# A change to a kernel

A Trainium2 kernel in raw Bass. Each change is traced through the code before it is run; then its result is given, and at the end why.

## The inputs

From the reference program:

~~~python
kernel_name = 'mk_seq_postln_d1_jaxref_r4_d61c99'
~~~

The reference program's inputs, by name, type and shape:

~~~text
L0_attn_x: float32 [8, 1024, 512]
L0_attn_wq: float32 [512, 512]
L0_attn_wk: float32 [512, 512]
L0_attn_wv: float32 [512, 512]
L0_attn_wout: float32 [512, 512]
L0_attn_lambda_q1: float32 [64]
L0_attn_lambda_q2: float32 [64]
L0_attn_lambda_k1: float32 [64]
L0_attn_lambda_k2: float32 [64]
L0_attn_subln_weight: float32 [128]
L0_ffn_gate_w: float32 [64, 512]
L0_ffn_w1: float32 [64, 352, 512]
L0_ffn_w2: float32 [64, 512, 352]
L0_ffn_w3: float32 [64, 352, 512]
L0_ffn_sw1: float32 [704, 512]
L0_ffn_sw2: float32 [512, 704]
L0_ffn_sw3: float32 [704, 512]
~~~

## The kernel

This version passes the check below. Parts that the changes do not touch are left out, as marked.

~~~python
import itertools
from contextlib import ExitStack
import numpy as np
import concourse.bass as bass
from concourse import mybir
F32 = mybir.dt.float32
F32R = mybir.dt.float32r
BF16 = mybir.dt.bfloat16
I32 = mybir.dt.int32
U32 = mybir.dt.uint32
ALU = mybir.AluOpType
ACT = mybir.ActivationFunctionType
AX = mybir.AxisListType
P = 128
BATCH, SEQ, DIM = 8, 1024, 512
TOKENS = BATCH * SEQ
KD = DIM // P
HALF = 64
SUBS = DIM // HALF
HEADS = SUBS // 2
VD = 2 * HALF
FREQ = HALF // 2
GROUP = P // FREQ
LAMBDA_INIT = 0.8 - 0.6 * float(np.exp(-0.3 * 12))
SCALE = 1.0 / (128**-0.5)
EPS = 1e-5
EXPERTS, TOPK, CAP, INTER = 64, 6, 128, 352
SHARED = 704
CHUNK = 512
DMA = 16
FULL = SHARED // P
REST = SHARED - FULL * P
UNITS = FULL + 1
GROUPS = TOKENS // CHUNK
TT = CHUNK // P
HT = -(-INTER // P)
FRONT = 2
assert REST == HALF
class Stage:
    def __init__(self, nc, name):
        self.nc, self.name, self.stack = nc, name, ExitStack()
    def __enter__(self):
        return self
    def __exit__(self, *error):
        return self.stack.__exit__(*error)
    def sbuf(self, name, shape, dt=F32):
        return self.stack.enter_context(self.nc.sbuf_tensor(f"{self.name}_{name}", shape, dt))
    def psum(self, name, shape, dt=F32):
        return self.stack.enter_context(self.nc.psum_tensor(f"{self.name}_{name}", shape, dt))
    def sem(self, name):
        return self.stack.enter_context(self.nc.semaphore(f"{self.name}_{name}"))
def split_product(nc, out, lhs, rhs, first, last):
    nc.tensor.matmul(out, lhs[0], rhs[0], start=first, stop=False)
    nc.tensor.matmul(out, lhs[0], rhs[1], start=False, stop=False)
    return nc.tensor.matmul(out, lhs[1], rhs[0], start=False, stop=last)
class SharedNet:
    def __init__(self, nc, st, x1_parts, total, sw13_t, sw2_t):
        self.nc, self.x1_parts, self.total, self.sw13_t, self.sw2_t = nc, x1_parts, total, sw13_t, sw2_t
        sizes = {"sw13": 4 * KD * SHARED, "x": 2 * KD * CHUNK, "sw2": 2 * UNITS * DIM, "hi": UNITS * CHUNK, "lo": FULL * CHUNK}
        self.room = st.sbuf("room", [P, sum(sizes.values())], F32R)
        at = dict(zip(sizes, itertools.accumulate(sizes.values(), initial=0)))
        part = {name: self.room[:, at[name] : at[name] + size] for name, size in sizes.items()}
        self.sw13 = [part["sw13"][:, i * 2 * KD * SHARED : (i + 1) * 2 * KD * SHARED].rearrange("p (k n) -> p k n", k=KD) for i in range(2)]
        self.sw2 = [part["sw2"][:, i * UNITS * DIM : (i + 1) * UNITS * DIM].rearrange("p (k n) -> p k n", k=UNITS) for i in range(2)]
# ... lines 65 to 73 left out
        self.silu, self.hid = rest[0:2], rest[2:4]
        self.ps_ab = self.z_buf = None
        self.held, self.shared_w13_in, self.shared_w2_in, self.w13_in, self.w2_in = st.sem("held"), st.sem("shared_w13_in"), st.sem("shared_w2_in"), st.sem("w13_in"), st.sem("w2_in")
        self.split_hi, self.split_lo, self.up_done, self.silu_done = st.sem("split_hi"), st.sem("split_lo"), st.sem("up_done"), st.sem("silu_done")
# ... lines 78 to 80 left out
    def load_x(self, sp, g, i, dst):
        sp.dma_start(
            dst.rearrange("p (t w) -> p t w", t=TT).bitcast(F32),
            self.x1_parts[bass.ds(g * TT, TT)].rearrange("t p w -> p t w")).then_inc(self.xt_in[i], DMA)
    def load_weights(self, sp, step):
        if step < 2:
            sp.dma_start(self.w13_raw, self.sw13_t[:, step * SHARED : (step + 1) * SHARED].rearrange("(k p) n -> p k n", p=P)).then_inc(self.shared_w13_in, DMA)
        elif step == 2:
            sp.dma_start(self.w2_raw, self.sw2_t[0 : 3 * P, :].rearrange("(k p) n -> p k n", p=P)).then_inc(self.shared_w2_in, DMA)
        else:
            sp.dma_start(self.w2_raw[:, 0:2, :], self.sw2_t[3 * P : 5 * P, :].rearrange("(k p) n -> p k n", p=P)).then_inc(self.shared_w2_in, DMA)
            for top in (0, REST):
                sp.dma_start(self.w2_raw[top : top + REST, 2, :], self.sw2_t[FULL * P : SHARED, :]).then_inc(self.shared_w2_in, DMA)
    def weights_of(self, i, step):
        if step < 2:
            return self.sw13[i][:, :, step * SHARED : (step + 1) * SHARED]
        return self.sw2[i][:, 3 * (step - 2) : 3 * (step - 2) + 3, :]
    def weights_high(self, act, step):
        if step < 2:
            act.wait_ge(self.shared_w13_in, DMA * (step + 1))
        else:
            act.wait_ge(self.shared_w2_in, DMA * (1, 4)[step - 2])
        self.nc.scalar.copy(self.weights_of(0, step), self.w13_raw if step < 2 else self.w2_raw).then_inc(self.split_hi, 1)
    def weights_low(self, dve, step):
        dve.wait_ge(self.split_hi, step + 1)
        raw = self.w13_raw if step < 2 else self.w2_raw
        self.nc.vector.tensor_tensor(self.weights_of(1, step), raw, self.weights_of(0, step).bitcast(F32), ALU.subtract).then_inc(self.split_lo, 1)
    def up(self, pe, g, u, mark, xt):
        if u >= 2 and mark != ";":
            pe.wait_ge(self.hid_done, UNITS * g + u + 1)
        parts = xt.rearrange("p (t l c w) -> p t l c w", t=TT, l=2, c=KD)
        tiles = [(0, u), (1, FULL + u)] if u < FULL else [(0, 2 * FULL)]
        for ab, tile in tiles[0:1] if mark == ":" else tiles[1:2] if mark == ";" else tiles:
            for c in range(KD):
                cols = slice(tile * P, tile * P + P)
                last = split_product(self.nc, self.ps_ab[u % 2][:, ab, :], (self.sw13[0][:, c, cols], self.sw13[1][:, c, cols]), (parts[:, :, 0, c, :], parts[:, :, 1, c, :]), c == 0, c == KD - 1)
        if mark != ":":
            last.then_inc(self.up_done, 1)
    def down(self, pe, dst, t, mark):
        toks = slice(t * P, t * P + P)
        half = FULL // 2
        for c in range(half) if mark == ":" else range(half, FULL) if mark == ";" else range(FULL):
            split_product(self.nc, dst, (self.hid_hi[:, c, toks], self.hid_lo[:, c, toks]), (self.sw2[0][:, c, :], self.sw2[1][:, c, :]), c == 0, False)
        if mark == ":":
            return
        self.nc.tensor.matmul(dst, self.hid_hi[:, FULL, toks], self.sw2[0][:, FULL, :], start=False, stop=False)
        self.nc.tensor.matmul(dst, self.hid_hi[:, FULL, toks], self.sw2[1][:, FULL, :], start=False, stop=True).then_inc(self.z_done, 1)
    def pe_piece(self, pe, g, piece):
        if piece[0] == "z":
            t = int(piece[1])
            pe.wait_ge(self.hid_lo_done, UNITS * (g + 1))
            pe.wait_ge(self.split_lo, 4)
            self.down(pe, self.ps_ab[t // 2][:, t % 2, :], t, piece[2:])
        else:
            u = int(piece[0])
            if piece == "0:":
                pe.wait_ge(self.split_lo, 2)
                pe.wait_ge(self.xt_in[0], DMA * (g + 1))
                pe.wait_ge(self.z_read, TT * (g + 1))
            self.up(pe, g, u, piece[1:], self.x_t)
    def act_piece(self, act, g, piece):
        if piece[0] != "z" and piece[1:] != ":":
            self.act_unit(act, g, int(piece[0]))
    def act_unit(self, act, g, u):
        n = UNITS * g + u
        w = P if u < FULL else REST
        act.wait_ge(self.up_done, n + 1 + UNITS)
        act.wait_ge(self.hid_done, n + 1)
        self.nc.scalar.activation(self.silu[u % 2][0:w, :], self.ps_ab[u % 2][0:w, 0, :], ACT.Silu).then_inc(self.silu_done, 1)
        act.wait_ge(self.hid_done, n + 3)
        if u == 0:
            act.wait_ge(self.z_done, TT * (g + 1))
        self.nc.scalar.copy(self.hid_hi[0:w, u, :], self.hid[u % 2][0:w, :]).then_inc(self.hid_hi_done, 1)
    def dve_piece(self, dve, g, piece):
        if piece[-1] == ":":
            return
        if piece[0] == "z":
            t = int(piece[1])
            self.z_copy(dve, g, t, self.ps_ab[t // 2][:, t % 2, :])
        else:
            self.dve_hid(dve, g, int(piece[0]))
            self.dve_hid_low(dve, g, int(piece[0]))
    def z_copy(self, dve, g, t, src):
        dve.wait_ge(self.z_done, TT * g + t + 1 + TT)
        dve.wait_ge(self.z_free, TT * g + t + 1)
        self.nc.vector.tensor_copy(self.z_buf[t][:], src).then_inc(self.z_read, 1)
    def dve_hid(self, dve, g, u):
        dve.wait_ge(self.silu_done, UNITS * g + u + 1)
        if u < FULL:
            self.nc.vector.tensor_tensor(self.hid[u % 2], self.ps_ab[u % 2][:, 1, :], self.silu[u % 2], ALU.mult).then_inc(self.hid_done, 1)
        else:
            self.nc.vector.tensor_tensor(self.hid[u % 2][0:REST, :], self.ps_ab[u % 2][REST:P, 0, :], self.silu[u % 2][0:REST, :], ALU.mult).then_inc(self.hid_done, 1)
    def dve_hid_low(self, dve, g, u):
        low, w = (self.hid_lo[:, u, :], P) if u < FULL else (self.hid_hi[REST:P, u, :], REST)
        dve.wait_ge(self.hid_hi_done, UNITS * g + u + 1)
        self.nc.vector.tensor_tensor(low, self.hid[u % 2][0:w, :], self.hid_hi[0:w, u, :].bitcast(F32), ALU.subtract).then_inc(self.hid_lo_done, 1)
    def add_z(self, pool, g, t):
        pool.wait_ge(self.z_read, TT * g + t + 1 + TT)
        pool.sem_inc(self.held, 1)
        self.nc.gpsimd.dma_start(self.total[bass.ds(g * CHUNK + t * P, P), :], self.z_buf[t][:], accum_op=ALU.add).then_inc(self.z_added, DMA)
def project(nc, x_t, w_qk, w_v, rope_plain, rope_cross, q_parts, k_parts, v_parts):
    x_view = x_t.rearrange("(k p) t -> p k t", p=P)
    with Stage(nc, "proj") as st:
# ... lines 184 to 217 left out
        PAIRS = 2 * SUBS // GROUP
        VT = CHUNK // P
        chunks = 2 * BATCH
        with nc.Block() as block:
            @block.sync
            def _(sp):
                sp.dma_start(x_raw[0][:], x_view[:, :, 0:CHUNK]).then_inc(x_in[0], DMA)
                for name in "qvk":
                    raw, source, _ = weights[name]
                    sp.dma_start(raw, source.rearrange("(k p) n -> p k n", p=P)).then_inc(w_in[name], DMA)
                    if name != "q":
                        i = "vk".index(name)
                        sp.dma_start(plain[i][:], rope_plain[i]).then_inc(tables_in[i], DMA)
                        sp.dma_start(cross[i][:], rope_cross[i]).then_inc(tables_in[i], DMA)
# ... lines 232 to 286 left out
            def _(dve):
# ... lines 288 to 290 left out
                nc.vector.tensor_tensor(x_lo[0][:], x_raw[0][:], x_hi[0][:].bitcast(F32), ALU.subtract).then_inc(x_lo_done, 1)
                for n, name in enumerate("qvk"):
                    raw, _, (high, low) = weights[name]
                    dve.wait_ge(w_hi, n + 1)
                    nc.vector.tensor_tensor(low, raw, high.bitcast(F32), ALU.subtract).then_inc(w_lo, 1)
                def qk_low(c, m):
                    dve.wait_ge(hi_done, PAIRS * c + m + 1)
                    nc.vector.tensor_tensor(out_lo[m % 2][:], turned[m % 2][:], out_hi[m % 2][:].bitcast(F32), ALU.subtract).then_inc(lo_done, 1)
                def v_low(c, m):
                    dve.wait_ge(v_hi_done, VT * c + m + 1)
                    nc.vector.tensor_tensor(v_out[m % 2][:, :, 1, :], ps_v[m % 2][:], v_out[m % 2][:, :, 0, :].bitcast(F32), ALU.subtract).then_inc(v_lo_done, 1)
# ... lines 302 to 358 left out
def attend(nc, sh, q_parts, k_parts, v_parts, x, lambdas, subln, w_out, gate_t, ident_in, before_in, empty_slots, x1, x1_parts, total, slots, load_experts):
    TILES = SEQ // P
    QT = 4
    QUADS = 2 * HEADS
    STEPS = QUADS * QT
    DIFF, TURN, LOW, VALUE, BACK, SQUARE, OUT, GATE, ROUTE, HIT, PLACE, SLOT = 1, 2, 3, 6, 9, 10, 24, 28, 30, 31, 32, 36
    VALUE_TILES = [(0, 1, 2, 3), (4, 5, 6), (7,)]
    HALF_TILES = TILES // 2
    LOADS_QK = 8
    BIG = 1.0e6
    with Stage(nc, "att") as st:
        sizes = [2 * CHUNK] * 2 + [2 * SEQ] * 2 + [TILES * 2 * VD, TILES * CHUNK, TILES * CHUNK] * 2
        ends = list(itertools.accumulate(sizes))
        views = [sh.room[:, end - size : end] for end, size in zip(ends, sizes)]
        q_buf = [views[i].rearrange("p (l c) -> p l c", l=2) for i in range(2)]
        k_buf = [views[2 + i].rearrange("p (l c) -> p l c", l=2) for i in range(2)]
# ... lines 375 to 405 left out
        before = st.sbuf("before", [P, P], BF16)
# ... lines 407 to 442 left out
        over = st.sbuf("over", [P, TOPK])
        first_slot = st.sbuf("first_slot", [P, TOPK])
        slot_f = st.sbuf("slot_f", [P, TOPK])
        slot_sum = st.sbuf("slot_sum", [P, TOPK])
        slot = [st.sbuf(f"slot{i}", [P, TOPK], I32) for i in range(QT)]
        entry = [st.sbuf(f"entry{i}", [P, TOPK, 2]) for i in range(QT)]
        ps_s = [st.psum(f"ps_s{s}", [P, SEQ]) for s in range(2)]
        sh.ps_ab = [bank[:].rearrange("p (a c) -> p a c", a=2) for bank in ps_s]
        sh.z_buf = [wo_raw[:, t, :] for t in range(TT)]
        ps_t = st.psum("ps_t", [P, TILES, P])
        ps_o = st.psum("ps_o", [P, CHUNK])
        ps_m = st.psum("ps_m", [P, 512])
        LOGITS, POS = slice(0, EXPERTS), slice(EXPERTS, 2 * EXPERTS)
        weights_in, lam_loaded, consts_in, pads_out = (st.sem(n) for n in ("weights_in", "lam_loaded", "consts_in", "pads_out"))
        held = st.sem("held")
        before_done = st.sem("before_done")
        weight_step = st.sem("weight_step")
        setup_pool, setup_dve, setup_act = st.sem("setup_pool"), st.sem("setup_dve"), st.sem("setup_act")
        qk_in = [st.sem(f"qk_in{i}") for i in range(2)]
        v_in = [st.sem(f"v_in{i}") for i in range(2)]
        s_done = [st.sem(f"s_done{s}") for s in range(2)]
        max_done = [st.sem(f"max_done{s}") for s in range(2)]
        exp_done = [st.sem(f"exp_done{s}") for s in range(2)]
        inv_done, weight_done, diff_done = st.sem("inv_done"), st.sem("weight_done"), st.sem("diff_done")
        t_done, hi_done, lo_done, rest_done, lo2_done = (st.sem(n) for n in ("t_done", "hi_done", "lo_done", "rest_done", "lo2_done"))
        value_done, out_t_done, back_done, raw_done, square_done = (st.sem(n) for n in ("value_done", "out_t_done", "back_done", "raw_done", "square_done"))
        rms_step, normed_done = st.sem("rms_step"), st.sem("normed_done")
        at_done, at_hi_done, at_lo_done = st.sem("at_done"), st.sem("at_hi_done"), st.sem("at_lo_done")
        x_loaded = [st.sem(f"x_loaded{i}") for i in range(2)]
        y_done, sum_done, stats_done, mv_done = (st.sem(n) for n in ("y_done", "sum_done", "stats_done", "mv_done"))
        ln_step, ln_done, x1_done = st.sem("ln_step"), st.sem("ln_done"), st.sem("x1_done")
        x1_stored = [st.sem(f"x1_stored{i}") for i in range(2)]
        parts_stored = st.sem("parts_stored")
        xt_done, xt_hi_done, xt_lo_done = st.sem("xt_done"), st.sem("xt_hi_done"), st.sem("xt_lo_done")
        gate_done, lmax_done, score_done = st.sem("gate_done"), st.sem("lmax_done"), st.sem("score_done")
        route_step, chosen_done, hit_step, mask_done = (st.sem(n) for n in ("route_step", "chosen_done", "hit_step", "mask_done"))
        pos_done, routed_done, seen_done, hit_pos_done, pos_k_done = (st.sem(n) for n in ("pos_done", "routed_done", "seen_done", "hit_pos_done", "pos_k_done"))
        slot_step, slot_done, token_done, entry_free = (st.sem(n) for n in ("slot_step", "slot_done", "token_done", "entry_free"))
        scattered = [st.sem(f"scattered{i}") for i in range(QT)]
        SETUP_POOL, SETUP_DVE = 6, 8
        ROUTE_STEPS, HIT_STEPS, SLOT_STEPS, RMS_STEPS, LN_STEPS = 4, 3, 4, 4, 3
        SCATTER = DMA * TOPK
        TILES_ALL = TOKENS // P
        LOADS = {2: 0, 4: 1, 5: 2, 7: 3}
        SPLITS = {3: 0, 5: 1, 6: 2, 8: 3}
        PIECES = ["0:", "0;", "1:", "1;", "2:", "2;", "3:", "3;", "4:", "4;", "5", None, "z0", "z1", "z2", "z3"]
        FIRST_PIECE = 7
        PIECE_AT = {FIRST_PIECE + len(PIECES) * g + i: (g, piece) for g in range(FRONT) for i, piece in enumerate(PIECES) if piece}
        X_LOADS = {FIRST_PIECE + len(PIECES) * g + PIECES.index("5") + 1: g + 1 for g in range(FRONT)}
        LAST_TURNS = SLOT - QT + 1
        END = FIRST_PIECE + len(PIECES) * FRONT
        def sp_front(sp, jl):
            if jl == 2:
                sp.wait_ge(t_done, BATCH * STEPS)
                sp.wait_ge(value_done, BATCH * QUADS - 1)
                sp.wait_ge(parts_stored, DMA * (TILES_ALL - GATE // QT + 1))
                sh.load_x(sp, 0, 0, sh.x_t)
            if jl in LOADS:
                step = LOADS[jl]
                if step in (1, 3):
                    sp.wait_ge(sh.split_lo, step)
                sh.load_weights(sp, step)
            if jl in X_LOADS:
                sp.wait_ge(sh.up_done, UNITS * (X_LOADS[jl] + 1))
                sh.load_x(sp, X_LOADS[jl], 0, sh.x_t)
        def pe_front(pe, jl):
            if jl in PIECE_AT:
                sh.pe_piece(pe, *PIECE_AT[jl])
        def act_front(act, jl):
            if jl in SPLITS:
                act.wait_ge(s_done[1], BATCH * STEPS)
                act.wait_ge(value_done, BATCH * QUADS - (1 if SPLITS[jl] < 2 else 0))
                sh.weights_high(act, SPLITS[jl])
            if jl - 1 in PIECE_AT:
                sh.act_piece(act, *PIECE_AT[jl - 1])
        def dve_front(dve, jl):
            if jl in SPLITS:
                sh.weights_low(dve, SPLITS[jl])
            if jl - 1 in PIECE_AT:
                sh.dve_piece(dve, *PIECE_AT[jl - 1])
        def pool_front(pool, g):
            for t in range(TT):
                sh.add_z(pool, g, t)
            pool.wait_ge(sh.z_added, DMA * TT * (g + 1))
            pool.sem_inc(sh.z_free, TT)
        def turns(mode):
            return range(SLOT - QT + 1 if mode == "last" else STEPS)
        def live(mode, jl, lag):
            return jl >= lag if mode == "first" else jl < lag if mode == "last" else True
        def quad(b, jl, lag):
            return QUADS * b + (jl - lag) // QT, (jl - lag) // QT % QUADS
        def tile(b, jl, lag):
            at = (jl - lag) // QT
            return TILES * b + at, at % TILES, TILES // 2 * b + at // 2
        def wait_past(eng, sem, value):
            if not isinstance(value, int) or value > 0:
                eng.wait_ge(sem, value)
        def load_qk(sp, b, q):
            th, h, i = q // HEADS, q % HEADS, q % 2
            own = slice(th * CHUNK, th * CHUNK + CHUNK)
            for s in range(2):
                src = slice((2 * h + s) * FREQ, (2 * h + s + 1) * FREQ)
                for ri in range(2):
                    at = s * HALF + ri * FREQ
                    sp.dma_start(q_buf[i][at : at + FREQ].bitcast(F32), q_parts[b, :, ri, src, own].rearrange("l f t -> f l t")).then_inc(qk_in[i], DMA)
                    sp.dma_start(k_buf[i][at : at + FREQ].bitcast(F32), k_parts[b, :, ri, src, :].rearrange("l f t -> f l t")).then_inc(qk_in[i], DMA)
        def load_v(sp, b, q):
            sp.dma_start(v_buf[q % 2][:].bitcast(F32), v_parts[b, q % HEADS].rearrange("(t p) c -> p t c", p=P)).then_inc(v_in[q % 2], DMA)
# ... lines 551 to 582 left out
        def pe_turns(pe, b, mode):
            for jl in turns(mode):
# ... lines 585 to 600 left out
                if live(mode, jl, TURN):
# ... lines 602 to 604 left out
                    for c in range(TILES):
                        if c == HALF_TILES:
                            wait_past(pe, lo2_done, j)
                        last = nc.tensor.matmul(
                            ps_t[:, c, :], diff[jl % 2][:, c * P : c * P + P], ident[:], is_transpose=True,
                            start=c <= HALF_TILES, stop=c < HALF_TILES or c == TILES - 1)
                    last.then_inc(t_done, 1)
                if piece == BACK % QT and live(mode, jl, BACK):
# ... lines 613 to 617 left out
                i = (jl - VALUE) % QT
                if i < len(VALUE_TILES) and live(mode, jl, VALUE):
                    qn, q = quad(b, jl, VALUE)
                    if i == 0:
# ... lines 622 to 626 left out
                    for c in VALUE_TILES[i]:
                        last = split_product(
                            nc, ps_o[:], (v_buf[q % 2][:, c, 0:VD], v_buf[q % 2][:, c, VD:]),
                            (diff_hi[q % 2][:, c, :], diff_lo[q % 2][:, c, :]), c == 0, c == TILES - 1)
                    if i == len(VALUE_TILES) - 1:
                        last.then_inc(value_done, 1)
                if piece == 0 and live(mode, jl, OUT):
# ... lines 634 to 636 left out
        def pe_scores(pe, b, jl):
# ... lines 638 to 643 left out
            for half in range(2):
                cols = slice(half * CHUNK, half * CHUNK + CHUNK)
                for m, (q_part, k_part) in enumerate(((0, 0), (0, 1), (1, 0))):
                    for s in range(2):
                        rows = slice(s * HALF, s * HALF + HALF)
# ... lines 649 to 651 left out
        def pe_turn_heads(pe, b, jl):
            n, _, _ = tile(b, jl, OUT)
            pe.wait_ge(normed_done, n + 1)
            wait_past(pe, routed_done, n)
            for h in range(HEADS):
                last = nc.tensor.transpose(ps_m[:, h * P : h * P + P], normed[:, h, :], ident[:])
            last.then_inc(at_done, 1)
        def pe_product(pe, b, jl):
            n, _, _ = tile(b, jl, OUT)
            pe.wait_ge(weight_step, 3)
            pe.wait_ge(at_lo_done, n + 1)
            for e in range(KD):
                last = split_product(nc, ps_m[:], (heads_t[0][:, e, :], heads_t[1][:, e, :]), (wo[0][:, e, :], wo[1][:, e, :]), e == 0, e == KD - 1)
            last.then_inc(y_done, 1)
        def pe_turn_x1(pe, b, jl):
            n, k, _ = tile(b, jl, OUT)
            pe.wait_ge(sum_done, n + 1)
            pe.wait_ge(x1_done, n + 1)
            for c in range(KD):
                last = nc.tensor.transpose(ps_m[:, c * P : c * P + P], x1_buf[k % 2][:, c * P : c * P + P], ident[:])
            last.then_inc(xt_done, 1)
# ... lines 673 to 745 left out
        def exp(act, b, jl, s):
            j, i = STEPS * b + jl, jl % 2
            act.wait_ge(max_done[s], j + 1)
            wait_past(act, diff_done, j - 1)
            if s == 0:
                q, t = jl // QT, jl % QT
                wait_past(act, normed_done, TILES * (b - 1) + QT * (q // HEADS) + t + 1)
                total = mass0[:, q // HEADS, t, q % HEADS : q % HEADS + 1]
            else:
                total = mass1[:, i : i + 1]
            nc.scalar.activation(prob[s][i][:], ps_s[s][:], ACT.Exp, bias=neg_max[:, s, i : i + 1], accum_out=total).then_inc(exp_done[s], 1)
        def dve_turns(dve, b, mode):
            for jl in turns(mode):
                piece = jl % QT
                n, k, pair = tile(b, jl, OUT)
                if live(mode, jl, LOW):
                    _, q = quad(b, jl, LOW)
                    t = (jl - LOW) % QT
                    own = (slice(None), slice(0, HALF_TILES), slice(t * P, t * P + P))
                    dve.wait_ge(hi_done, STEPS * b + jl - LOW + 1)
                    nc.vector.tensor_tensor(diff_lo[q % 2][own], ps_t[:, 0:HALF_TILES, :], diff_hi[q % 2][own].bitcast(F32), ALU.subtract).then_inc(lo_done, 1)
# ... lines 767 to 796 left out
                if piece == 0 and live(mode, jl, GATE):
                    read_routed(dve, n - 1, live(mode, jl, PLACE))
                    dve.wait_ge(routed_done, n)
                    nc.vector.tensor_reduce(logit_max[:], routed[:, LOGITS], AX.X, ALU.max, negate=True).then_inc(lmax_done, 1)
                elif piece == 0 and live(mode, jl, PLACE):
                    read_last_positions(dve)
# ... lines 803 to 819 left out
        def dve_route(dve, b, jl, place):
            r, k, _ = tile(b, jl, ROUTE)
            done = ROUTE_STEPS * r
            if place == 0:
# ... lines 824 to 826 left out
                dve.sem_inc(held, 1)
                nc.vector.max(top_val[:], score_exp[:]).then_inc(route_step, 1)
            if place == 1:
                dve.wait_ge(route_step, done + 2)
                dve.sem_inc(held, 1)
                nc.vector.max_index(top_idx[:], top_val[:], score_exp[:]).then_inc(route_step, 1)
                dve.wait_ge(entry_free, r + 1)
                nc.vector.tensor_scalar(entry[k % QT][:, :, 1], top_val[:, 0:TOPK], score_inv[:], None, ALU.mult).then_inc(route_step, 1)
        def dve_hit(dve, b, jl):
            r, _, _ = tile(b, jl, HIT)
            dve.wait_ge(route_step, ROUTE_STEPS * r + 3)
            dve.wait_ge(hit_pos_done, r + 1)
            nc.vector.tensor_tensor(
                hit[:], iota[:].unsqueeze(1).to_broadcast([P, TOPK, EXPERTS]),
                top_idx[:, 0:TOPK].unsqueeze(2).to_broadcast([P, TOPK, EXPERTS]), ALU.is_equal).then_inc(hit_step, 1)
        def read_routed(dve, n, placed):
            dve.wait_ge(gate_done, n + 1)
            wait_past(dve, score_done, n)
            if placed:
                dve.wait_ge(pos_done, n)
                nc.vector.tensor_copy(routed[:], ps_m[:, 0 : 2 * EXPERTS]).then_inc(routed_done, 1)
                see_mask(dve)
            else:
                nc.vector.tensor_copy(routed[:, LOGITS], ps_m[:, LOGITS]).then_inc(routed_done, 1)
        def read_last_positions(dve):
            dve.wait_ge(pos_done, TILES_ALL)
            nc.vector.tensor_copy(routed[:, POS], ps_m[:, POS]).then_inc(routed_done, 1)
            see_mask(dve)
        def see_mask(dve):
            nc.vector.tensor_tensor(mask_seen[:], mask_seen[:], mask[:], ALU.add).then_inc(seen_done, 1)
        def row_max(dve, b, jl, s):
            i = jl % 2
            dve.wait_ge(s_done[s], STEPS * b + jl + 1)
            nc.vector.tensor_reduce(neg_max[:, s, i : i + 1], ps_s[s][:], AX.X, ALU.max, negate=True).then_inc(max_done[s], 1)
        def pool_norm(pool, n, par, t, j):
            pool.wait_ge(exp_done[0], j + 1)
# ... lines 863 to 899 left out
        def pool_hit_pos(pool, n):
            pool.wait_ge(routed_done, n + 2)
            pool.wait_ge(hit_step, HIT_STEPS * (n + 1))
            pool.wait_ge(pos_k_done, n + 1)
            nc.gpsimd.tensor_tensor(hit_pos[:], hit[:], routed[:, POS].unsqueeze(1).to_broadcast([P, TOPK, EXPERTS]), ALU.mult).then_inc(hit_pos_done, 1)
        def pool_choose(pool, n, par):
            pool.wait_ge(route_step, ROUTE_STEPS * n + 3)
            pool.sem_inc(held, 1)
            nc.gpsimd.tensor_copy(chosen[par][:], top_idx[:, 0:TOPK]).then_inc(chosen_done, 1)
            pool.wait_ge(hit_step, HIT_STEPS * n + 1)
            nc.gpsimd.tensor_tensor(hit3[:], hit[:, 0 : TOPK // 2, :], hit[:, TOPK // 2 :, :], ALU.add).then_inc(hit_step, 1)
            pool.wait_ge(hit_step, HIT_STEPS * n + 2)
            nc.gpsimd.tensor_tensor(hit2[:], hit3[:, 0, :], hit3[:, 1, :], ALU.add).then_inc(hit_step, 1)
            pool.wait_ge(hit_step, HIT_STEPS * n + 3)
            pool.wait_ge(seen_done, n + 1)
            nc.gpsimd.tensor_tensor(mask[:], hit2[:], hit3[:, 2, :], ALU.add).then_inc(mask_done, 1)
        def pool_scatter(pool, n, at):
# ... lines 917 to 921 left out
            nc.gpsimd.tensor_scalar(over[:], pos_k[:], float(CAP), BIG, ALU.is_ge, ALU.mult).then_inc(slot_step, 1)
            nc.gpsimd.tensor_scalar(first_slot[:], chosen[par][:], float(CAP), None, ALU.mult).then_inc(slot_step, 1)
            nc.gpsimd.tensor_copy(entry[four][:, :, 0], token[:].to_broadcast([P, TOPK])).then_inc(token_done, 1)
            pool.wait_ge(slot_step, done + 2)
            nc.gpsimd.tensor_tensor(slot_f[:], first_slot[:], pos_k[:], ALU.add).then_inc(slot_step, 1)
            pool.wait_ge(token_done, 2 * n + 1)
            pool.sem_inc(held, 1)
            nc.gpsimd.tensor_scalar(token[:], token[:], float(P), None, ALU.add).then_inc(token_done, 1)
            pool.wait_ge(slot_step, done + 3)
            nc.gpsimd.tensor_tensor(slot_sum[:], slot_f[:], over[:], ALU.add).then_inc(slot_step, 1)
# ... lines 932 to 938 left out
            for c in range(TOPK):
                nc.gpsimd.indirect_dma_start(
                    slots, bass.IndirectOffsetOnAxis(ap=slot[four][:, c : c + 1], axis=0), entry[four][:, c, :], None,
                    bounds_check=EXPERTS * CAP - 1, oob_is_err=False,
                ).then_inc(scattered[four], DMA)
        with nc.Block() as block:
            @block.sync
            def _(sp):
# ... lines 947 to 960 left out
                sp_turns(sp, BATCH, "last")
                for jl in range(LAST_TURNS, END + 1):
                    sp_front(sp, jl)
                sp.wait_ge(sh.split_lo, 4)
# ... lines 965 to 973 left out
            def _(pe):
                pe.sem_inc(sh.up_done, UNITS)
                pe.sem_inc(sh.z_done, TT)
                pe.wait_ge(consts_in, 2 * DMA)
                pe.wait_ge(before_done, 2)
                pe.wait_ge(setup_dve, SETUP_DVE)
                pe_turns(pe, 0, "first")
                with pe.Fori(1, BATCH) as b:
                    pe_turns(pe, b, "steady")
                pe_turns(pe, BATCH, "last")
                for jl in range(LAST_TURNS, END + 1):
                    pe_front(pe, jl)
            @block.scalar
            def _(act):
                act.wait_ge(setup_dve, 2)
                nc.scalar.activation(lam_exp[:], lam_sum[:], ACT.Exp).then_inc(setup_act, 1)
                act_turns(act, 0, "first")
                with act.Fori(1, BATCH) as b:
                    act_turns(act, b, "steady")
                act_turns(act, BATCH, "last")
                for jl in range(LAST_TURNS, END + 1):
                    act_front(act, jl)
            @block.vector
            def _(dve):
# ... lines 998 to 1000 left out
                dve.wait_ge(consts_in, 2 * DMA)
                nc.vector.tensor_scalar(neg_ident[:], ident[:], -1.0, None, ALU.mult).then_inc(before_done, 1)
                nc.vector.tensor_copy(before[:], before_f[:]).then_inc(before_done, 1)
                dve.wait_ge(lam_loaded, DMA)
# ... lines 1005 to 1020 left out
                dve_turns(dve, BATCH, "last")
                for jl in range(LAST_TURNS, END + 1):
                    dve_front(dve, jl)
            @block.gpsimd
            def _(pool):
# ... lines 1026 to 1052 left out
                pool_scatter(pool, TILES_ALL - 1, TILES_ALL - 1)
                for g in range(FRONT):
                    pool_front(pool, g)
def load_first(sp, sh, w13_t, e):
    sp.dma_start(sh.w13_raw, w13_t[e].rearrange("(k p) n -> p k n", p=P)).then_inc(sh.w13_in, DMA)
def load_second(sp, sh, w2_t, e):
    last = INTER - (HT - 1) * P
    sp.dma_start(sh.w2_raw[:, 0 : HT - 1, :], w2_t[e, 0 : (HT - 1) * P, :].rearrange("(k p) n -> p k n", p=P)).then_inc(sh.w2_in, DMA)
    sp.dma_start(sh.w2_raw[0:last, HT - 1, :], w2_t[e, (HT - 1) * P : INTER, :]).then_inc(sh.w2_in, DMA)
def experts(nc, sh, x1, slots, w13_t, w2_t, ident_in, total, out):
    SIX, FOUR, MIXED = 6, 4, 10
    PURE = list(range(FRONT + MIXED + 1, GROUPS))
    LAST = INTER - (HT - 1) * P
    FIN = 3
    assert SIX * MIXED + FOUR == EXPERTS
    with Stage(nc, "exp") as st:
# ... lines 1069 to 1119 left out
        fin_out = [st.sem(f"fin_out{i}") for i in range(2)]
        PLAN6 = [["0:", "0;", "1:"], ["1;", "2:", "2;"], ["3:", "3;", "4"], ["5", "z0:", "z0;"], ["z1:", "z1;", "z2:"], ["z2;", "z3:", "z3;"]]
        PLAN4 = [["0:", "0;", "1"], ["2", "3", "4"], ["5", "z0", "z1"], ["z2", "z3:", "z3;"]]
        FINISH = {g: list(range(5 * q, 5 * q + 5)) for q, g in enumerate(PURE)}
        def of_g(g):
            return (SIX * g - SIX * FRONT, SIX // 2 * g - SIX // 2 * FRONT)
        def load_w13(sp, e):
            load_first(sp, sh, w13_t, e)
        def load_w2(sp, e):
            load_second(sp, sh, w2_t, e)
        def w13_high(act, e):
            act.wait_ge(w13_in, DMA * (e + 1))
            nc.scalar.copy(w13[0], w13_raw).then_inc(w13_hi_done, 1)
        def w2_high(act, e):
            act.wait_ge(w2_in, 2 * DMA * (e + 1))
            nc.scalar.copy(w2[0][:, 0 : HT - 1, :], w2_raw[:, 0 : HT - 1, :])
            nc.scalar.copy(w2[0][0:LAST, HT - 1, :], w2_raw[0:LAST, HT - 1, :]).then_inc(w2_hi_done, 1)
        def w13_low(dve, e):
            dve.wait_ge(w13_hi_done, e + 1)
            nc.vector.tensor_tensor(w13[1], w13_raw, w13[0].bitcast(F32), ALU.subtract).then_inc(w13_lo_done, 1)
        def w2_low(dve, e):
            dve.wait_ge(w2_hi_done, e + 1)
            full, rest = (slice(0, P), slice(0, HT - 1)), (slice(0, LAST), HT - 1)
            nc.vector.tensor_tensor(w2[1][full], w2_raw[full], w2[0][full].bitcast(F32), ALU.subtract)
            nc.vector.tensor_tensor(w2[1][rest], w2_raw[rest], w2[0][rest].bitcast(F32), ALU.subtract).then_inc(w2_lo_done, 1)
        def sp_group(sp, g, plan, final):
            for r in range(len(plan)):
                e = of_g(g)[0] + r
                if r == len(plan) - 1:
                    sp.wait_ge(up_done, UNITS * (g + 2))
                    sp.sem_inc(held, 1)
                    sh.load_x(sp, g + 1, 0, x_t[0])
                if not (final and r == len(plan) - 1):
                    sp.wait_ge(w2_lo_done, e + 1)
                    load_w2(sp, e + 1)
                if not (final and r >= len(plan) - 2):
                    sp.wait_ge(w13_lo_done, e + 2)
                    load_w13(sp, e + 2)
        def sp_pure(sp, g):
            q = g - PURE[0]
            if q == 0:
                sp.wait_ge(ey_done, EXPERTS + 1)
            if g + 1 < GROUPS:
                sp.wait_ge(up_done, UNITS * (g + 1))
                sh.load_x(sp, g + 1, (q + 1) % 2, x_t[(q + 1) % 2])
            if q == 0:
                sp.wait_ge(added, DMA * EXPERTS)
            for f in FINISH[g]:
                load_rows(sp, f)
        def load_rows(sp, f):
            if f >= FIN:
                sp.wait_ge(fin_normed, f - FIN + 1)
            sp.wait_ge(z_added, DMA * TT * (f + 1))
            sp.dma_start(fin[f % FIN], total[f * CHUNK : (f + 1) * CHUNK, :].rearrange("(p t) d -> p t d", t=TT)).then_inc(fin_in[f % FIN], DMA)
        def pe_group(pe, g, plan):
            for r in range(len(plan)):
                e, i, pair = of_g(g)[0] + r, r % 2, of_g(g)[1] + r // 2
                pe.wait_ge(gathered[i], DMA * (pair + 1))
# ... lines 1178 to 1207 left out
        def pe_pure(pe, g):
            q = g - PURE[0]
            pe.wait_ge(xt_in[q % 2], DMA * (q // 2 + 1 if q % 2 else PURE[0] + q // 2 + 1))
            for u in range(UNITS):
                if q == 0 and u < 2:
                    pe.wait_ge(z_read, TT * (g + 1))
                elif u < 2:
                    pe.wait_ge(hid_done, UNITS * g + u + 1)
                sh.up(pe, g, u, "", x_t[q % 2])
                if u == 0 and q:
                    pe_down(pe, g - 1)
        def pe_down(pe, g):
            pe.wait_ge(hid_lo_done, UNITS * (g + 1))
            if g == PURE[0]:
                pe.wait_ge(ye_done, EXPERTS + 1)
            for t in range(TT):
                if g > PURE[0]:
                    pe.wait_ge(z_read, TT * g + t + 1)
                sh.down(pe, z_banks[t][:], t, "")
        def act_group(act, g, plan, final):
            for r in range(len(plan)):
                e, i = of_g(g)[0] + r, r % 2
                act.wait_ge(xet_done, e + 2)
# ... lines 1231 to 1235 left out
                nc.scalar.activation(e_silu[:], ps_a[:, 0:INTER], ACT.Silu).then_inc(esilu_done, 1)
                if not (final and r == len(plan) - 1):
                    w13_high(act, e + 1)
                sh.act_piece(act, g, plan[r][1])
# ... lines 1240 to 1248 left out
        def act_pure(act, g):
            q = g - PURE[0]
            for u in range(UNITS):
                sh.act_unit(act, g, u)
                if u == 0 and q:
                    act_finish(act, FINISH[g - 1][4])
                if u >= 2:
                    act_finish(act, FINISH[g][u - 2])
        def act_finish(act, f):
            i = f % FIN
            act.wait_ge(fin_ready, f + 1)
            if f >= 2:
                act.wait_ge(fin_out[f % 2], DMA * (f // 2))
            for t in range(TT):
                last = nc.scalar.activation(done[f % 2][:, t, :], fin[i][:, t, :], ACT.Identity, bias=shift[i][:, t : t + 1], scale=rstd[i][:, t : t + 1])
            last.then_inc(fin_normed, 1)
            act.wait_ge(fin_normed, f + 1)
            act.dma_start(out[f * CHUNK : (f + 1) * CHUNK, :].rearrange("(p t) d -> p t d", t=TT), done[f % 2]).then_inc(fin_out[f % 2], DMA)
        def dve_group(dve, g, plan, final):
            for r in range(len(plan)):
                e, i = of_g(g)[0] + r, r % 2
                dve.wait_ge(xet_hi_done, e + 1)
# ... lines 1271 to 1279 left out
                nc.vector.tensor_tensor(e_hid_t[1][0:LAST, HT - 1, :], ps_et[0:LAST, (HT - 1) * P : HT * P], e_hid_t[0][0:LAST, HT - 1, :].bitcast(F32), ALU.subtract).then_inc(eht_copied, 1)
                if not (final and r == len(plan) - 1):
                    w13_low(dve, e + 1)
                sh.dve_piece(dve, g, plan[r][2])
        def dve_pure(dve, g):
            q = g - PURE[0]
            for u in range(UNITS):
                sh.dve_hid(dve, g, u)
                if u == 0 and q:
                    dve_down(dve, g - 1)
                sh.dve_hid_low(dve, g, u)
                if u:
                    dve_finish(dve, FINISH[g][u - 1])
        def dve_down(dve, g):
            for t in range(TT):
                sh.z_copy(dve, g, t, z_banks[t][:])
        def dve_finish(dve, f):
            i = f % FIN
            dve.wait_ge(fin_in[i], DMA * (f // FIN + 1))
            for t in range(TT):
                last = nc.vector.bn_stats(fin_stats[i][:, t, :], fin[i][:, t, :])
            last.then_inc(fin_stats_done, 1)
            dve.wait_ge(fin_stats_done, f + 1)
            if f >= FIN:
                dve.wait_ge(fin_ready, f - FIN + 1)
            for t in range(TT):
                last = nc.vector.bn_aggr(mean_var[i][:, t, :], fin_stats[i][:, t, :])
            last.then_inc(fin_mv_done, 1)
        def pick(pool, e, r):
            i = r % 2
            nc.gpsimd.tensor_copy(rows[r][:], row_of[:, bass.ds(e, 1)]).then_inc(row_picked, 1)
            nc.gpsimd.tensor_copy(gates[i][:], gate_of[:, bass.ds(e, 1)]).then_inc(gate_picked, 1)
            pool.wait_ge(row_picked, e + 1)
            pool.wait_ge(xet_done, e)
            pool.sem_inc(held, 1)
            nc.gpsimd.indirect_dma_start(
                xe[i][:], None, x1, bass.IndirectOffsetOnAxis(ap=rows[r][:, 0:1], axis=0),
                bounds_check=TOKENS + CAP - 1, oob_is_err=False,
            ).then_inc(gathered[i], DMA)
        def z_tiles(pieces):
            return [int(p[1]) for p in pieces if p[0] == "z" and p[-1] != ":"]
        def pool_after(pool, g, r, plan):
            pool.wait_ge(added, DMA * (of_g(g)[0] + r + 1))
            pool.sem_inc(ye_free, 1)
            for t in z_tiles(plan[r]):
                sh.add_z(pool, g, t)
        def pool_z_free(pool, g, r, plan):
            tiles = z_tiles(plan[r])
            if tiles:
                pool.wait_ge(z_added, DMA * (TT * g + tiles[-1] + 1))
                pool.sem_inc(z_free, len(tiles))
        def pool_group(pool, g, plan, first, final):
            for r in range(len(plan)):
                e, i = of_g(g)[0] + r, r % 2
                before = (g, r - 1, plan) if r else (g - 1, SIX - 1, PLAN6)
                if not (final and r == len(plan) - 1):
                    pick(pool, e + 1, (r + 1) % len(plan))
                if not (first and r == 0):
                    pool_after(pool, *before)
# ... lines 1339 to 1341 left out
                nc.gpsimd.indirect_dma_start(
                    total, bass.IndirectOffsetOnAxis(ap=rows[r][:, 0:1], axis=0), ye[i][:], None,
                    bounds_check=TOKENS + CAP - 1, compute_op=ALU.add,
                ).then_inc(added, DMA)
            if final:
                pool_after(pool, g, len(plan) - 1, plan)
                pool_z_free(pool, g, len(plan) - 1, plan)
        def pool_pure(pool, g):
            if g > PURE[0]:
                pool_down(pool, g - 1)
            for f in FINISH[g]:
                pool_finish(pool, f)
        def pool_down(pool, g):
            for t in range(TT):
                sh.add_z(pool, g, t)
                pool.wait_ge(z_added, DMA * (TT * g + t + 1))
                pool.sem_inc(z_free, 1)
        def pool_finish(pool, f):
            i = f % FIN
            pool.wait_ge(fin_mv_done, f + 1)
            if f >= FIN:
                pool.wait_ge(fin_normed, f - FIN + 1)
            nc.gpsimd.tensor_tensor(var_eps[i][:], mean_var[i][:, :, 1], eps_col[:], ALU.add).then_inc(fin_step, 1)
            nc.gpsimd.tensor_tensor(neg_mean[i][:], zeros[:], mean_var[i][:, :, 0], ALU.subtract).then_inc(fin_step, 1)
            pool.wait_ge(fin_step, 3 * f + 2)
            nc.gpsimd.tensor_tensor(rstd[i][:], var_eps[i][:], pow_col[:], ALU.pow).then_inc(fin_step, 1)
            pool.wait_ge(fin_step, 3 * f + 3)
            nc.gpsimd.tensor_tensor(shift[i][:], neg_mean[i][:], rstd[i][:], ALU.mult).then_inc(fin_ready, 1)
        with nc.Block() as block:
            @block.sync
            def _(sp):
# ... lines 1373 to 1375 left out
                load_w13(sp, 1)
                with sp.Fori(FRONT, FRONT + MIXED) as g:
                    sp_group(sp, g, PLAN6, False)
                sp_group(sp, FRONT + MIXED, PLAN4, True)
                for g in PURE:
                    sp_pure(sp, g)
# ... lines 1382 to 1386 left out
            def _(pe):
# ... lines 1388 to 1393 left out
                for w in range(2):
                    nc.tensor.transpose(ps_y[:, w * EXPERTS : (w + 1) * EXPERTS], table[:, :, w], ident[0:EXPERTS, 0:EXPERTS]).then_inc(table_t, 1)
                with pe.Fori(FRONT, FRONT + MIXED) as g:
                    pe_group(pe, g, PLAN6)
                pe_group(pe, FRONT + MIXED, PLAN4)
                for g in PURE:
                    pe_pure(pe, g)
                pe_down(pe, GROUPS - 1)
            @block.scalar
            def _(act):
                act.sem_inc(ye_done, 1)
                w13_high(act, 0)
                with act.Fori(FRONT, FRONT + MIXED) as g:
                    act_group(act, g, PLAN6, False)
                act_group(act, FRONT + MIXED, PLAN4, True)
                for g in PURE:
                    act_pure(act, g)
                act_finish(act, FINISH[PURE[-1]][4])
                act_finish(act, GROUPS - 1)
            @block.vector
            def _(dve):
# ... lines 1415 to 1419 left out
                w13_low(dve, 0)
                with dve.Fori(FRONT, FRONT + MIXED) as g:
                    dve_group(dve, g, PLAN6, False)
                dve_group(dve, FRONT + MIXED, PLAN4, True)
                for g in PURE:
                    dve_pure(dve, g)
# ... lines 1426 to 1428 left out
            def _(pool):
# ... lines 1430 to 1437 left out
                nc.gpsimd.indirect_dma_start(
                    xe[0][:], None, x1, bass.IndirectOffsetOnAxis(ap=rows[0][:, 0:1], axis=0),
                    bounds_check=TOKENS + CAP - 1, oob_is_err=False,
                ).then_inc(gathered[0], DMA)
                pool_group(pool, FRONT, PLAN6, True, False)
                with pool.Fori(FRONT + 1, FRONT + MIXED) as g:
                    pool_group(pool, g, PLAN6, False, False)
                pool_group(pool, FRONT + MIXED, PLAN4, False, True)
                pool.wait_ge(fin_const, 3)
                for g in PURE:
# ... lines 1448 to 1450 left out
def layer(nc, x, x_t, w_qk, w_v, w_out, lambdas, subln, gate_t, w13_t, w2_t, sw13_t, sw2_t, rope, ident, before, empty_slots, out):
    q_parts = nc.dram_tensor("q_parts", (BATCH, 2, 2, SUBS * FREQ, SEQ), F32).ap()
    k_parts = nc.dram_tensor("k_parts", (BATCH, 2, 2, SUBS * FREQ, SEQ), F32).ap()
    v_parts = nc.dram_tensor("v_parts", (BATCH, HEADS, SEQ, 2 * VD), F32).ap()
    x1 = nc.dram_tensor("x1", (TOKENS + CAP, DIM), F32).ap()
    x1_parts = nc.dram_tensor("x1_parts", (TOKENS // P, P, 2 * DIM), F32).ap()
    total = nc.dram_tensor("total", (TOKENS + CAP, DIM), F32).ap()
    slots = nc.dram_tensor("slots", (EXPERTS * CAP, 2), F32).ap()
    project(nc, x_t, w_qk, w_v, (rope[0], rope[2]), (rope[1], rope[3]), q_parts, k_parts, v_parts)
    def load_experts(sp):
        load_first(sp, sh, w13_t, 0)
        load_second(sp, sh, w2_t, 0)
# ... lines 1463 to 1466 left out
def shape_constants():
    inv = 1.0 / 10000.0 ** (np.arange(0, HALF, 2)[: HALF // 2].astype(np.float64) / HALF)
    angle = np.outer(np.arange(SEQ), inv)
    cos = np.tile(np.cos(angle).astype(np.float32).T, (GROUP, 1))
    sin = np.tile(np.sin(angle).astype(np.float32).T, (GROUP, 1))
    plain, cross = np.stack([cos, sin], 1), np.stack([-sin, cos], 1)
    rope = np.stack([plain * np.float32(SCALE), cross * np.float32(SCALE), plain, cross])
    ident = np.eye(P, dtype=np.float32)
    before = np.triu(np.ones((P, P), np.float32), 1)
    empty = np.zeros((EXPERTS * CAP, 2), np.float32)
    empty[:, 0] = TOKENS + np.tile(np.arange(CAP), EXPERTS)
    return {"rope": np.ascontiguousarray(rope), "ident": ident, "before": before, "empty_slots": empty}
def by_rotation(w):
    w = w.reshape(SUBS // GROUP, GROUP, FREQ, 2, DIM)
    return w.transpose(0, 3, 1, 2, 4).reshape(DIM, DIM).T
def kernel(**inputs):
    import concourse.bacc as bacc
    from concourse.bass_utils import run_bass_kernel_spmd
    a = {name.removeprefix("L0_"): np.asarray(value) for name, value in inputs.items()}
    x = a["attn_x"].reshape(TOKENS, DIM)
    sw1, sw3 = a["ffn_sw1"], a["ffn_sw3"]
    full = SHARED // P * P
    arrays = {
# ... lines 1490 to 1494 left out
        "lambdas": np.stack([a[f"attn_lambda_{n}"] for n in ("q1", "q2", "k1", "k2")]),
        "subln": a["attn_subln_weight"][:, None],
        "gate_t": a["ffn_gate_w"].T,
        "w13_t": np.concatenate([a["ffn_w1"].transpose(0, 2, 1), a["ffn_w3"].transpose(0, 2, 1)], 2),
# ... lines 1499 to 1505 left out
    for name, value in arrays.items():
        arrays[name] = value = np.ascontiguousarray(value)
        args[name] = nc.dram_tensor(f"in_{name}", value.shape, mybir.dt.from_np(value.dtype), kind="ExternalInput").ap()
    out = nc.dram_tensor("out", (TOKENS, DIM), F32, kind="ExternalOutput").ap()
# ... lines 1510 to 1513 left out
~~~

## The check

Each version is built for the chip and then run in the instruction-level simulator with its race detector on. The run must end, and the outputs must be finite and agree with the reference within bounds. A version can fail by a data race, a semaphore race, a deadlock, NaN or inf, wrong values, a read of memory that it has not written, or a refusal by the build. The simulator fills memory that was never written with NaN and refuses most reads of bytes that still belong to an earlier tile.

## Change 1, to the kernel above

~~~diff
--- before.py
+++ after.py
@@ -485,12 +485,13 @@
         TILES_ALL = TOKENS // P
         LOADS = {2: 0, 4: 1, 5: 2, 7: 3}
         SPLITS = {3: 0, 5: 1, 6: 2, 8: 3}
-        PIECES = ["0:", "0;", "1:", "1;", "2:", "2;", "3:", "3;", "4:", "4;", "5", None, "z0", "z1", "z2", "z3"]
-        FIRST_PIECE = 7
-        PIECE_AT = {FIRST_PIECE + len(PIECES) * g + i: (g, piece) for g in range(FRONT) for i, piece in enumerate(PIECES) if piece}
-        X_LOADS = {FIRST_PIECE + len(PIECES) * g + PIECES.index("5") + 1: g + 1 for g in range(FRONT)}
         LAST_TURNS = SLOT - QT + 1
-        END = FIRST_PIECE + len(PIECES) * FRONT
+        PIECES = [(g, piece) for g in range(FRONT) for piece in ["0", "1", "2", "3", "4", "5", "z0", "z1", "z2", "z3"]]
+        FIRST_PIECE = 9
+        OPEN = [jl for jl in range(FIRST_PIECE, LAST_TURNS + len(PIECES)) if jl % QT in (1, 2) or jl >= LAST_TURNS]
+        PIECE_AT = dict(zip(OPEN, PIECES))
+        X_LOADS = {jl + 1: g + 1 for jl, (g, piece) in PIECE_AT.items() if piece == "5"}
+        END = max(PIECE_AT) + 1
         def sp_front(sp, jl):
             if jl == 2:
                 sp.wait_ge(t_done, BATCH * STEPS)
~~~

### Trace

1. Hunk by hunk, in one block:
 - `PIECES` becomes 20 pairs (g, piece), with unsplit names "0".."5" and no `None`.
 - `FIRST_PIECE` goes from 7 to 9. `OPEN` lists the slots `jl % QT in (1, 2) or jl >= LAST_TURNS`, and `PIECE_AT` zips it with `PIECES`.
 - `X_LOADS` and `END` are derived from it.
 - Touched: `sh.x_t`, `sh.sw13`, `ps_ab` (the banks of `ps_s`), `z_buf`, and `xt_in[0]`, `split_lo`, `z_read`, `up_done`, `hid_done`, `z_done`, `z_free`.

2. Schedule by hand. `LAST_TURNS` = 36-4+1 = 33. `OPEN` begins 9, 10, 13, 14, 17, 18, 21, 22, 25, 26, 29, 30, then 33 to 52. For g=0, "0" is at 9, "1" at 10, "2" at 13, "3" at 14, "4" at 17, "5" at 18, and z0..z3 at 21, 22, 25, 26. For g=1, "0" is at 29, "1" at 30, "2" at 33, "5" at 36, and z0..z3 at 37..40. `zip` stops at 20 pairs. `END` = 41, and the final loops reach 41, so the `jl - 1` consumers see slot 40. No piece is lost.

3. Do the X loads fit? `X_LOADS` = {19: 1, 37: 2}. SP at 19 waits `up_done` >= 12: 6 from the opening `pe.sem_inc(sh.up_done, UNITS)` and 6 from g=0, whose last unit is at 18. At 37 it waits for 18, supplied by slot 36. Both counts can be met, and the overwrite of `x_t` follows the reads of the previous group.

4. Do the unsplit names work in `up`? With mark "", `tiles` is taken whole, `last` is incremented once, and u >= 2 waits `hid_done >= UNITS * g + u + 1`. `act_piece` tests `piece[1:] != ":"` and `dve_piece` tests `piece[-1] == ":"`; "0" passes both and is handled once. `down` with mark "" runs the whole FULL range. Counts per group stay 6 and 4.

5. Does `pe_piece` still make its entry waits? The code reads `if piece == "0:":` followed by `pe.wait_ge(self.split_lo, 2)`, `pe.wait_ge(self.xt_in[0], DMA * (g + 1))` and `pe.wait_ge(self.z_read, TT * (g + 1))`. The new list holds "0", never "0:". The branch is therefore dead for g=0 and g=1, and all three waits are gone from these pieces.

6. First trip, slot 9, g=0, u=0. SP at slot 2 issues `sh.load_x(sp, 0, 0, sh.x_t)`, which increments `xt_in[0]` by 16 on completion. PE then runs `split_product` on `parts` of `self.x_t`, and `up` makes no wait for u=0. Could another path order the DMA before PE? Among the printed lines, only the dead branch waits on `xt_in[0]` in this stage. A later issue slot on PE is no wait: the Trainium skill's DMA page gives the full completion increment as the ordering that says data has landed. SP's later waits on `split_lo` or `up_done` are not waits on this load's semaphore, `xt_in[0]`. The write of `x_t` and the matmul's read are unordered. The interior of `pe_turns` is partly left out; no printed line there supplies the wait.

7. The weights: `weights_low` for steps 0 and 1 runs on DVE at slots 3 and 5. PE at slot 8 enters work with waits such as `normed_done`, which might transitively cover `split_lo` 2; the producers of `normed_done` are left out, so this read is not counted.

8. Middle trip, slots 26 to 30. DVE handles g=0's z copies one slot later: z0 at 22, z1 at 23, z2 at 26, z3 at 27, reading `ps_ab[0]` for t=0,1 and `ps_ab[1]` for t=2,3. PE at 29 writes `ps_ab[0]` and at 30 `ps_ab[1]` for g=1. The guard was `z_read >= 8`, now dead, and u < 2 has no `hid_done` wait. No printed line in `up` or `pe_piece` orders the "1" at 30 after the copy of z3. Elapsed slots may make a collision unlikely in time, yet supply no visible edge. At 29 the g=1 load of `x_t`, issued at 19, is also unawaited, a second instance of step 6.

9. Last trip, and a hang check. z0 for g=1 at 37 waits `hid_lo_done >= 12`, supplied by DVE at 37 for unit "5". That needs ACT's 37 and PE's 36, all earlier than PE's wait, so there is no cycle. z copies of g=1 wait `z_free` from `pool_front(0)`, which follows the last scatter; DVE reaches them at 38, after the turns end at 32. No shortage of increments is seen, since removing waits cannot starve one.

10. Weighing. The first and surest fault is the PE read of `x_t` at slot 9 against SP's load, with no wait on `xt_in[0]`; it is unordered even if the data usually arrives in time. The PSUM reuse at 29 and 30 comes second. Stale values are possible only on a late DMA. The forecast is that the race detector reports unordered accesses to the same memory.

Verdict before the run: it fails with a data race (chance of passing: 3 in 100).

### Result

The version failed with a data race.

~~~text
PsumBankConflict: PSUM bank conflict (core 0): PE WRITE(att_ps_s1) and the earlier DVE READ(att_ps_s1) both use PSUM bank 3, partitions 0-31, and nothing orders them: the earlier instruction is DVE instruction #2800 and engine PE is only synchronized with DVE instructions through #2799.
Prior Instruction I-8390 : DVE TensorCopy wait:S[sh_z_free]>=4 out=[dt.float32@att_wo_raw_set+1536:[[2048, 128], [1, 512]]] in=[dt.float32@att_ps_s1_set+512:[[1024, 128], [1, 512]]]  update:S[sh_z_read]++1
Current Instruction I-5106 :  PE Matmult out=[dt.float32@att_ps_s1_set+512:[[1024, 128], [1, 512]]] in=[dt.float32r@sh_room_set+11264:[[27136, 128], [1024, 4], [1, 128]], dt.float32r@sh_room_set+768:[[27136, 128], [1, 128]]] start_tensor_calc=True stop_tensor_calc=False tile_size=(128, 128) tile_position=(0, 0) 
~~~

## Trying a fix

Steps 5 and 8 found it: DVE #2800 is g=0's z3 copy (`z_free` 4, `wo_raw`+1536); PE's start matmul (weights +768, tile 6) is unit "1" on `ps_ab[1]`. Waking the dead `"0:"` branch restores all three waits; renaming the piece would halve `up`.

~~~diff
--- before.py
+++ after.py
@@ -134,5 +134,5 @@
         else:
             u = int(piece[0])
-            if piece == "0:":
+            if piece in ("0", "0:"):
                 pe.wait_ge(self.split_lo, 2)
                 pe.wait_ge(self.xt_in[0], DMA * (g + 1))
~~~

The waits run before unit "0" at slots 9 and 29. At 29, `z_read` 8 covers the z3 copy at DVE's 27, and `xt_in[0]` 32 the load issued at 19; at 9, `split_lo` 2 comes from slots 3 and 5. All producers precede, so no cycle is expected, and the expert plans' `"0:"` still matches. The remaining risk is an order inside the left-out turns that the new slots upset. Chance of passing: 88 in 100.

The patched version passed the check.

The run confirms that the check is quiet; the patched version was not run on a chip. The patch cures the fault: the copies now precede the matmul. As in the passing kernel, the wait is wider than unit "0" needs, since unit "0" at 29 also awaits the copies of `ps_ab[1]`. No run tested `split_lo` or `xt_in[0]` alone. "`z_read` 8 covers the z3 copy" rests on an opening count of `TT` in left-out lines.

## Why change 1 failed

The passing kernel was protected by the name `"0:"`, under which `z_read` >= 8 held g=1's units back; `up` adds no wait for `u < 2`. The rule is in the Trainium skill's PSUM page: a TensorE write and a VectorE read of one bank and quadrant at once collide, with an error and wrong data. On hardware the two could collide if DVE lags; this was not run.

The trace in hindsight. The forecast of a data race was right. Step 5 decided it by finding the dead branch; step 8 followed it to the reported pair.

Step 10 is false in "The first and surest fault is the PE read of `x_t` at slot 9": the message names `att_ps_s1`, the PSUM reuse that the step put second. The `x_t` load has no live wait on `xt_in[0]`, but no run shows a race on it: units "0" at 9 and 29 read `x_t` before this matmul without a report, so "unordered" in step 6 is not shown either. The patched version has neither doubt, since all three waits return.

PE was synchronized with DVE through #2799, so g=0's z0 and z1 reads of `ps_ab[0]` are ordered before this matmul. Step 10 also counts the reuse at 29 as a fault; the failing run passed unit "0" at 29 without a report, so only the reuse at 30 is shown. Step 7 rested on left-out lines and a guess about `normed_done`.

To carry over. When a change renames or merges the strings of a schedule table, check each string comparison that consumes them, and list the waits that sit behind any comparison that no longer matches.
